# A change to a kernel

A Trainium2 kernel in raw Bass. Each change is traced through the code before it is run; then its result is given, and at the end why.

## The inputs

From the reference program:

~~~python
kernel_name = 'mk_decoder_postln_d1_seqx_r8_f940e2'
~~~

The reference program's inputs, by name, type and shape:

~~~text
x: float32 [16, 128, 256]
fside_S2_0: float32 [128]
ctx_2048: float32 [16, 128, 256]
L0_attn_wq: float32 [256, 256]
L0_attn_wk: float32 [256, 256]
L0_attn_wv: float32 [256, 256]
L0_attn_wo: float32 [256, 256]
L0_attn_fq1_w: float32 [16, 16]
L0_attn_fq1_b: float32 [16]
L0_attn_fq2_w: float32 [16, 16]
L0_attn_fq2_b: float32 [16]
L0_attn_fk1_w: float32 [16, 16]
L0_attn_fk1_b: float32 [16]
L0_attn_fk2_w: float32 [16, 16]
L0_attn_fk2_b: float32 [16]
L0_attn_norm_w: float32 [16]
L0_xattn_k: float32 [16, 256]
L0_ffn_gate_W_packed: int32 [2048, 128]
L0_ffn_gate_scales: float32 [2048, 8]
L0_ffn_up_W_packed: int32 [2048, 128]
L0_ffn_up_scales: float32 [2048, 8]
L0_ffn_down_W_packed: int32 [256, 1024]
L0_ffn_down_scales: float32 [256, 64]
~~~

## The kernel

This version passes the check below. Parts that the changes do not touch are left out, as marked.

~~~python
import concourse.bass as bass
from concourse import mybir
from contextlib import ExitStack
F32 = mybir.dt.float32
F32R = mybir.dt.float32r
I32 = mybir.dt.int32
ALU = mybir.AluOpType
ACT = mybir.ActivationFunctionType
AX = mybir.AxisListType
P = 128
B, S, D = 16, 128, 256
H, DK = 16, 16
NB = 4
G = B // NB
T = NB * S
KT = D // P
HT = 8
CH, CI = 16, 8
F = 2048
NT = F // P
QC = 256
NQ = F // QC
NTOEP = 4
LN_EPS = 1e-5
RMS_EPS = 1e-5
STEPS = 10
def count(eng, sem, per_group, g, k):
    value = per_group * g + k
    if isinstance(value, int) and value <= 0:
        return
    eng.wait_ge(sem, value)
def nothing(*_):
    pass
def decoder_layer(nc, x, xT, ctx, ctxT, wq, wk, wvT, woT, fT, bias, skip, toep,
# ... lines 35 to 38 left out
    xT_v = xT.rearrange("(k p) t -> p k t", p=P)
    ctxT_v = ctxT.rearrange("(k p) t -> p k t", p=P)
    with ExitStack() as stack:
        def sb(name, shape, dt=F32):
            return stack.enter_context(nc.sbuf_tensor(name, shape, dt))
        def sem(name):
            return stack.enter_context(nc.semaphore(name))
# ... lines 46 to 48 left out
        wo_sb = sb("wo_sb", [P, KT, D])
# ... lines 50 to 58 left out
        b_small = sb("b_small", [P, 6])
# ... lines 60 to 62 left out
        with ExitStack() as early:
            def sbe(name, shape, dt=F32):
                return early.enter_context(nc.sbuf_tensor(name, shape, dt))
# ... lines 66 to 69 left out
        xT_lo = sb("xT_lo", [P, KT, T], F32R)
        inter_lo = sb("inter_lo", [P, 2, T], F32R)
        xT_hi = sb("xT_hi", [P, KT, T], F32R)
        x_sb = sb("x_sb", [P, NB, D])
# ... lines 74 to 84 left out
        ctx_sb = sb("ctx_sb", [P, NB, D])
# ... lines 86 to 95 left out
        psum = [stack.enter_context(nc.psum_tensor(f"bank{i}", [P, T], F32)) for i in range(8)]
# ... lines 97 to 100 left out
        def sems(*names):
            return [sem(n) for n in names]
        ld_fold, ld_wo, ld_small, ld_xT, ld_x, ld_ctxT, ld_ctx, stored = sems(
            "ld_fold", "ld_wo", "ld_small", "ld_xT", "ld_x", "ld_ctxT", "ld_ctx", "stored")
        ld_w = sems("ld_w_even", "ld_w_odd")
        ld_toep = sems(*[f"ld_toep{i}" for i in range(NTOEP)])
        fold_mm, proj_mm, v_mm, s_mm, o_mm, ms_mm, rT_mm, wo_mm, x1T_mm = sems(
            "fold_mm", "proj_mm", "v_mm", "s_mm", "o_mm", "ms_mm", "rT_mm", "wo_mm", "x1T_mm")
        y_mm, cT_mm, skip_mm, x2T_mm, gate_mm, up_mm, down_mm = sems(
            "y_mm", "cT_mm", "skip_mm", "x2T_mm", "gate_mm", "up_mm", "down_mm")
        foldhi_ready, foldlo_ready, wvhi_ready, wvlo_ready, xhi_ready, xlo_ready = sems(
            "foldhi_ready", "foldlo_ready", "wvhi_ready", "wvlo_ready", "xhi_ready", "xlo_ready")
        q2_ready, v_ready, sq_ready, wide_ready, rT_ready, x1T_ready = sems(
            "q2_ready", "v_ready", "sq_ready", "wide_ready", "rT_ready", "x1T_ready")
        x2hi_ready, gelu_ready, ihi_ready, relu_ready, whi_ready = sems(
            "x2hi_ready", "gelu_ready", "ihi_ready", "relu_ready", "whi_ready")
        dve_const, bd_ready, qk_ready, sm_ready, on_ready, z_ready, conv_ready = sems(
            "dve_const", "bd_ready", "qk_ready", "sm_ready", "on_ready", "z_ready", "conv_ready")
        ms_ready, newton_step, rms_ready, half_ready, sk_ready, x2lo_ready, inter_ready, ilo_ready = sems(
            "ms_ready", "newton_step", "rms_ready", "half_ready", "sk_ready", "x2lo_ready", "inter_ready", "ilo_ready")
# ... lines 121 to 143 left out
        raw_wk = raw_k[:].rearrange("p k (a n) -> p (k a) n", n=D)[:, 0:KT, :]
        def channels(tile, kt, h):
            return tile[:, kt, :].rearrange("p (b c) -> p b c", c=S)[:, :, h * CI:(h + 1) * CI]
        def pairs(tile, i):
            return tile[:, i, :].rearrange("p (k b j i) -> p k b j i", k=KT, b=NB, i=CI)
        units = [(m, c) for c in range(NQ) for m in range(3)]
        NU = 2 * len(units)
# ... lines 151 to 154 left out
        for n in range(4):
            slots[n] = scores[4 * n:4 * n + 4]
        pause = ("pause", 0)
        slots[4] = [scores[16], ("squares", 0), ("squares", 1)]
        slots[5] = [("sums", 0), ("sums", 1), ("rms", 0)]
        slots[6] = [pause, pause, ("wide", 0)]
        slots[7] = [("factor", 0), pause, pause]
        slots[8] = [("outproj", 0), ("outproj", 1), pause]
        slots[9] = [("norm", 0), pause, ("x1T", 0)]
        slots[10] = [pause, pause, conv[0]]
        for n in range(5):
            slots[11 + n] = conv[3 * n + 1:3 * n + 4]
        def with_piece(name, k):
            return name in ("rms", "factor", "norm") or name == "score" and k % 2 == 1
        SECOND = [(1, 1, 1), (1, 1, 1), (1, 0, 1), (1, 0, 1), (1, 0, 1), (1, 0, 0), (0, 1, 1), (1, 1, 1), (1, 0, 1),
                  (1, 0, 0), (0, 1, 1), (1, 0, 1), (1, 0, 1), (1, 1, 1), (1, 0, 1), (1, 0, 1)]
        START = 3
        FIRST = START + 4 + sum(with_piece(*stage) for slot in slots for stage in slot)
        UNITS_FIRST = FIRST // 2 + 2
        def schedule(eng, turn, front, gate, up, down, unpack):
            pieces = iter(range(NU + 4))
            def beside(times=1):
                for _ in range(times):
                    for n in pieces:
                        unpack(n)
                        break
            def run(g, stages):
                for name, k in stages:
                    if name in front:
                        front[name](g, k)
            def slot(prev, g, s, times=(0, 0, 0)):
                each = -(-len(slots[s]) // 3)
                for i, part in enumerate((gate, up, down)):
                    beside(times[i])
                    part(prev, s)
                    if g is not None:
                        run(g, slots[s][i * each:(i + 1) * each])
            beside(START)
            turn(None, None, 0, lambda pair: beside(1))
            for s in range(NT):
                for stage in slots[s]:
                    run(0, [stage])
                    if with_piece(*stage):
                        beside()
            turn(None, 0, 1, lambda pair: beside(pair // 2))
            for s in range(NT):
                slot(0, 1, s, SECOND[s])
            with eng.Fori(2, G) as g:
                turn(g - 2, g - 1, g)
                for s in range(NT):
                    slot(g - 1, g, s)
            turn(G - 2, G - 1, None)
            for s in range(NT):
                slot(G - 1, None, s)
            turn(G - 1, None, None)
        def spread_waits(eng, g, u):
            mt, hc, b = u // 8, u // 4 % 2, u % 4
            count(eng, qk_ready, 4, g, 2 * mt + 1)
            if u >= 4:
                count(eng, s_mm, 16, g, u - 3)
            elif u < 2:
                count(eng, y_mm, 16, g, 0)
                count(eng, conv_ready, 16, g, 0)
            return mt, hc, b
        block = stack.enter_context(nc.Block())
        @block.sync
        def _(sp):
            def load(g):
                tok, seq = (g * T, g * NB) if isinstance(g, int) else (sp.snap(g * T), sp.snap(g * NB))
                count(sp, v_mm, 2, g, 0)
                sp.dma_start(xT_sb[:], xT_v[:, :, bass.ds(tok, T)]).then_inc(ld_xT, 16)
                if isinstance(g, int):
                    sp.wait_ge(*((z_ready, 16 * g) if g else (fold_mm, 4)))
                else:
                    count(sp, stored, 16, g, -16)
                sp.dma_start(ctxT_sb[:], ctxT_v[:, :, bass.ds(tok, T)]).then_inc(ld_ctxT, 16)
                count(sp, x2_ready, NB, g, 0)
                sp.dma_start(x_sb[:], x_v[:, bass.ds(seq, NB), :]).then_inc(ld_x, 16)
                sp.dma_start(ctx_sb[:], ctx_v[:, bass.ds(seq, NB), :]).then_inc(ld_ctx, 16)
            sp.dma_start(raw_wq, wq.rearrange("(k p) n -> p k n", p=P)).then_inc(ld_fold, 16)
            sp.dma_start(raw_wk, wk.rearrange("(k p) n -> p k n", p=P)).then_inc(ld_fold, 16)
            def fetch(u):
                m, c = units[u]
                codes, scales = packed[m]
                sp.dma_start(raw_w[:, u % 2, :], codes[:, c * QC:(c + 1) * QC]).then_inc(ld_w[u % 2], 16)
                src = scales[:, c * QC:(c + 1) * QC].unsqueeze(1).broadcast_to([HT, P // HT, QC])
                sp.dma_start(raw_s[:, u % 2, :], src).then_inc(ld_w[u % 2], 16)
            fetch(0)
            fetch(1)
            load(0)
            for u in range(2, len(units)):
                if u == UNITS_FIRST:
                    load(1)
                sp.wait_ge(scale_ready, 2 * u - 2)
                fetch(u)
            with sp.Fori(2, G) as g:
                load(g)
            sp.wait_ge(stored, 16 * G)
        @block.gpsimd
        def _(pool):
# ... lines 255 to 263 left out
            masks = ((head_one, HT, DK), (skip_mat, CH, CI))
            for tile, n, w in masks:
                nc.gpsimd.affine_select(out=tile[:], in_=tile[:], compare_op=ALU.is_ge, fill=0.0, base=0,
                                        pattern=[[-w, n], [0, w]], channel_multiplier=1).then_inc(pool_mask, 1)
            pool.wait_ge(pool_mask, 2)
            for tile, n, w in masks:
                nc.gpsimd.affine_select(out=tile[:], in_=tile[:], compare_op=ALU.is_ge, fill=0.0, base=w - 1,
                                        pattern=[[w, n], [0, w]], channel_multiplier=-1).then_inc(const_ready, 1)
            nc.gpsimd.affine_select(out=ident[:], in_=ident[:], compare_op=ALU.not_equal, fill=1.0,
                                    base=0, pattern=[[-1, P]], channel_multiplier=1).then_inc(const_ready, 1)
            nc.gpsimd.affine_select(out=causal[:], in_=causal[:], compare_op=ALU.is_ge, fill=0.0,
                                    base=0, pattern=[[1, P]], channel_multiplier=-1).then_inc(const_ready, 1)
            pool.wait_ge(dve_const, 7)
            def unpack(step):
                n = step - 2
                if n < 0 or n >= NU:
                    return
                pool.wait_ge(relu_ready, 2 * n + 2)
                pool.wait_ge(sum4_ready, n + 1)
                nc.gpsimd.tensor_tensor(relu6[:, n % 2], relu4[:, n % 2], relu6[:, n % 2], ALU.subtract)\
                    .then_inc(sum6_ready, 1)
                pool.wait_ge(sum6_ready, n + 1)
                pool.wait_ge(scale_ready, n + 1)
                if n >= 2:
                    pool.wait_ge(whi_ready, n - 1)
                    pool.wait_ge(wlo_ready, n - 1)
                nc.gpsimd.tensor_tensor(weight[:, n % 2], relu6[:, n % 2], sgn_scale[:, n % 3], ALU.mult)\
                    .then_inc(deq_ready, 1)
            def rstd(g, ln):
                count(pool, ve_ready[ln], 2, g, 2)
                nc.gpsimd.tensor_tensor(ve[:, ln, :], ve[:, ln, :], minus_half[:].broadcast_to([P, NB]),
                                        ALU.pow).then_inc(rstd_ready[ln], 1)
            def spread(g, u):
                mt, hc, b = spread_waits(pool, g, u)
                nc.gpsimd.tensor_tensor(qbd[:, u % 4, :].rearrange("p (h c) -> p h c", c=S),
                                        qT_sb[:, mt, b * S:(b + 1) * S].unsqueeze(1).broadcast_to([P, 4, S]),
                                        head_sel[:, 4 * hc:4 * hc + 4].unsqueeze(2).broadcast_to([P, 4, S]),
                                        ALU.mult).then_inc(spread_ready[1], 1)
            def score(g, u):
                if u + 2 < 16 and u % 2:
                    spread(g, u + 2)
            def norm(g, _):
                rstd(g, 0)
            def x1T(g, _):
                products(g, 0)
            def skip_products(g):
                count(pool, x1_ready, NB, g, NB)
                count(pool, ld_ctx, 16, g, 16)
                count(pool, s_mm, 16, g, 16)
                nc.gpsimd.tensor_tensor(prod_sb[:].rearrange("p k t -> p (k t)"),
                                        x_sb[:].rearrange("p b f -> p (b f)"),
                                        ctx_sb[:].rearrange("p b f -> p (b f)"), ALU.mult).then_inc(prod_ready, 1)
            def conv(g, h):
                if h < CH - 1:
                    products(g, h + 1)
                if h == CH - 2:
                    skip_products(g)
            def products(g, h):
                if h == 0:
                    count(pool, ld_ctxT, 16, g, 16)
                    count(pool, s_mm, 16, g, 16)
                if h >= 2:
                    count(pool, y_mm, 16, g, h - 1)
                for kt in range(KT):
                    if h == 0:
                        count(pool, x1T_ready, 2, g, kt + 1)
                    v_i = channels(x1T_sb, kt, h).unsqueeze(2).broadcast_to([P, NB, CI, CI])
                    c_j = channels(ctxT_sb, kt, h).unsqueeze(3).broadcast_to([P, NB, CI, CI])
                    nc.gpsimd.tensor_tensor(pairs(kv_sb, h % 2)[:, kt], v_i, c_j, ALU.mult).then_inc(kv_ready, 1)
            def turn(done, prev, g, beside=nothing):
                if prev is not None:
                    rstd(prev, 1)
                if g is not None:
                    for pair in range(4):
                        beside(pair)
                    spread(g, 1)
                if done is not None:
                    rstd(done, 2)
                    at = done * NB if isinstance(done, int) else pool.snap(done * NB)
                    count(pool, res_ready, NB, done, NB)
                    pool.dma_start(out_v[:, bass.ds(at, NB), :], res_sb).then_inc(stored, 16)
            schedule(pool, turn, {"score": score, "norm": norm, "x1T": x1T, "conv": conv}, nothing, nothing, nothing, unpack)
        @block.scalar
        def _(act):
            act.dma_start(f_small[:], fT.rearrange("n p e -> p n e")).then_inc(ld_small, 16)
            act.dma_start(b_small[:, 0:5], bias).then_inc(ld_small, 16)
            act.dma_start(skip_sb[:], skip).then_inc(ld_small, 16)
            act.dma_start(wv_sb[:], wvT.rearrange("(k p) n -> p k n", p=P)).then_inc(ld_wo, 16)
            act.dma_start(wo_sb[:], woT.rearrange("(k p) n -> p k n", p=P)).then_inc(ld_wo, 16)
            for i in range(4):
                act.wait_ge(fold_mm, i + 1)
                nc.scalar.activation(fold_hi[:, i].rearrange("p k n -> p (k n)"), fb[i][:, :], ACT.Copy)\
                    .then_inc(foldhi_ready, 1)
            act.wait_ge(ld_wo, 32)
            nc.scalar.activation(wv_hi[:], wv_sb[:], ACT.Copy).then_inc(wvhi_ready, 1)
            act.wait_ge(filled, 8)
            act.wait_ge(bd_ready, 1)
            def unpack(step):
                if 1 <= step <= NU:
                    n = step - 1
                    act.wait_ge(code_ready, n + 1)
                    if n >= 2:
                        act.wait_ge(sum6_ready, n - 1)
                    nc.scalar.activation(relu4[:, n % 2], code[:, n % 3], ACT.Relu, bias=act_bias[:, 0:1],
                                         scale=0.125)\
                        .then_inc(relu_ready, 1)
# ... lines 370 to 373 left out
                if 3 <= step <= NU + 2:
                    q = step - 3
                    act.wait_ge(deq_ready, q + 1)
                    (m, c), w = units[q // 2], q % 2
                    nc.scalar.activation(ffn_hi[:, m, w, c * QC:(c + 1) * QC], weight[:, q % 2], ACT.Copy)\
                        .then_inc(whi_ready, 1)
            def proj(g, p):
                is_q = p % 4 == 0
                count(act, proj_mm, 8, g, p + 1)
                count(act, qk_ready, 4, g, p // 2 - 1)
                if p < 4:
                    count(act, cT_mm, 2, g, 0)
                nc.scalar.activation(gate_q[:, (p // 2) % 2, :], fb[0][:, :], ACT.Identity,
                                     scale=DK ** -0.5 if is_q else 1.0,
                                     bias=b_small[:, 5:6] if is_q else b_small[:, 3:4]).then_inc(q2_ready, 1)
            def vproj(g, j):
                count(act, v_mm, 2, g, j + 1)
                count(act, o_mm, 16, g, 0)
                nc.scalar.activation(
                    v_sb[:, 2 * j:2 * j + 2].rearrange("p b t (w e) -> p (b t) w e", e=DK)[:, :, 0:3:2, :],
                    fb[2 + j][:, :].rearrange("p (n w e) -> p n w e", w=2, e=DK), ACT.Copy).then_inc(v_ready, 1)
            def spread(g, u):
                mt, hc, b = spread_waits(act, g, u)
                for k in range(4):
                    h = 4 * hc + k
                    last = nc.scalar.activation(qbd[:, u % 4, k * P:(k + 1) * P], qT_sb[:, mt, b * S:(b + 1) * S],
                                                ACT.Copy, scale=head_sel[:, h:h + 1])
                last.then_inc(spread_ready[0], 1)
            def score(g, u):
                if u + 2 < 16 and u % 2 == 0:
                    spread(g, u + 2)
            def squares(g, mt):
                count(act, o_mm, 16, g, 8 * mt + 8)
                count(act, spread_ready[0], 8, g, 4 * mt + 4)
                count(act, spread_ready[1], 8, g, 4 * mt + 4)
                nc.scalar.activation(rms_sb[:, mt, :], fb[2 + mt][:, :], ACT.Square).then_inc(sq_ready, 1)
            def wide(g, _):
                count(act, ms_mm, 2, g, 2)
                count(act, rms_ready, 1, g, 1)
                nc.scalar.activation(rms_sb[:].rearrange("p k (n e) -> p (k n) e", e=DK),
                                     inv_rms[:].unsqueeze(2).broadcast_to([P, NB * H, DK]), ACT.Copy)\
                    .then_inc(wide_ready, 1)
            def factor(g, _):
                for mt in range(KT):
                    count(act, rT_mm, 2, g, mt + 1)
                    nc.scalar.activation(fac_sb[:, mt, :], fb[mt][:, :], ACT.Copy).then_inc(rT_ready, 1)
            def x1T(g, _):
                for j in range(KT):
                    count(act, x1T_mm, 2, g, j + 1)
                    nc.scalar.activation(x1T_sb[:, j, :], fb[2 + j][:, :], ACT.Copy).then_inc(x1T_ready, 1)
            def load_filter(g, h):
                if h < NTOEP - 1:
                    count(act, y_mm, 16, g, 0)
                else:
                    count(act, y_mm, 16, g, h - NTOEP + 1)
                act.dma_start(toep_sb[:, h % NTOEP, :], toep[h]).then_inc(ld_toep[h % NTOEP], 16)
            def conv(g, h):
                if h + NTOEP - 1 < CH:
                    load_filter(g, h + NTOEP - 1)
            def norm(g, _):
                for h in range(NTOEP - 1):
                    load_filter(g, h)
            def turn(done, prev, g, beside=nothing):
                if g is not None:
                    for kt in range(KT):
                        count(act, ld_xT, 16, g, 16)
                        nc.scalar.activation(xT_hi[:, kt, :], xT_sb[:, kt, :], ACT.Copy)\
                            .then_inc(xhi_ready, 1)
                    for p in range(0, 8, 2):
                        proj(g, p)
                        beside(p // 2)
                    spread(g, 0)
                    vproj(g, 0)
                if prev is not None:
                    for w in range(2):
                        count(act, x2T_mm, 2, prev, w + 1)
                        nc.scalar.activation(x2T_hi[:, w, :], x2T_ps[w][:, :], ACT.Copy).then_inc(x2hi_ready, 1)
                if g is not None:
                    vproj(g, 1)
            def gelu(g, n):
                count(act, gate_mm, NT, g, n + 1)
                if n >= 2:
                    count(act, down_mm, NT, g, n - 1)
                nc.scalar.activation(inter[:, n % 2, :], gate_ps[:, :], ACT.Gelu_apprx_tanh).then_inc(gelu_ready, 1)
            def inner_hi(g, n):
                count(act, inter_ready, NT, g, n + 1)
                if n >= 2:
                    count(act, down_mm, NT, g, n - 1)
                nc.scalar.activation(inter_hi[:, n % 2, :], inter[:, n % 2, :], ACT.Copy).then_inc(ihi_ready, 1)
            schedule(act, turn, {"score": score, "squares": squares, "wide": wide, "factor": factor, "x1T": x1T,
                                 "norm": norm, "conv": conv},
                     gelu, inner_hi, nothing, unpack)
        @block.vector
        def _(dve):
            dve.wait_ge(ld_small, 48)
            dve.wait_ge(const_ready, 4)
            for i in range(4):
                nc.vector.tensor_tensor(f_bd[:, i, :].rearrange("p (h e) -> p h e", e=DK), head_one[:],
                                        f_small[:, i, :].unsqueeze(1).broadcast_to([P, HT, DK]), ALU.mult)\
                    .then_inc(dve_const, 1)
            nc.vector.tensor_copy(head_sel[:], head_one[:, :, 0]).then_inc(dve_const, 1)
            nc.vector.tensor_scalar(skip_mat[:], skip_mat[:], skip_sb[:, 0:1], None, ALU.mult).then_inc(dve_const, 1)
            nc.vector.tensor_scalar(b_small[:, 5:6], b_small[:, 1:2], DK ** -0.5, None, ALU.mult).then_inc(bd_ready, 1)
            for i in range(4):
                dve.wait_ge(foldhi_ready, i + 1)
                nc.vector.tensor_tensor(fold_lo[:, i].rearrange("p k n -> p (k n)"), fb[i][:, :],
                                        fold_hi[:, i].rearrange("p k n -> p (k n)").bitcast(F32), ALU.subtract)\
                    .then_inc(foldlo_ready, 1)
            dve.wait_ge(ld_wo, 32)
            nc.vector.tensor_scalar(wo_sb[:], wo_sb[:], b_small[:, 4:5], None, ALU.mult).then_inc(dve_const, 1)
            dve.wait_ge(wvhi_ready, 1)
            nc.vector.tensor_tensor(wv_lo[:], wv_sb[:], wv_hi[:].bitcast(F32), ALU.subtract)\
                .then_inc(wvlo_ready, 1)
            dve.wait_ge(dve_const, 7)
            def unpack(n):
                if 2 <= n <= NU + 1:
                    q = n - 2
                    dve.wait_ge(relu_ready, 2 * q + 1)
                    nc.vector.scalar_tensor_tensor(relu4[:, q % 2], code[:, q % 3], -0.125, relu4[:, q % 2],
                                                   ALU.mult, ALU.subtract).then_inc(sum4_ready, 1)
                if n >= 4:
                    q = n - 4
                    (m, c), w = units[q // 2], q % 2
                    dve.wait_ge(whi_ready, q + 1)
                    nc.vector.tensor_tensor(ffn_lo[:, m, w, c * QC:(c + 1) * QC], weight[:, q % 2],
                                            ffn_hi[:, m, w, c * QC:(c + 1) * QC].bitcast(F32), ALU.subtract)\
                        .then_inc(wlo_ready, 1)
                if n < NU:
# ... lines 502 to 511 left out
                    nc.vector.scalar_tensor_tensor(sgn_scale[:, n % 3], sgn_scale[:, n % 3].bitcast(I32), 4.0, raw_s[:, u % 2],
                                                   ALU.subtract, ALU.mult).then_inc(scale_ready, 1)
            def proj(g, p):
                mt, is_q = p // 4, p % 4 == 1
                count(dve, proj_mm, 8, g, p + 1)
                count(dve, q2_ready, 4, g, p // 2 + 1)
                if is_q:
                    count(dve, on_ready, 2, g, 0)
                else:
                    count(dve, skip_mm, 2, g, 0)
                nc.vector.scalar_tensor_tensor((qT_sb if is_q else kT_sb)[:, mt, :], fb[1][:, :],
                                               b_small[:, 0:1] if is_q else b_small[:, 2:3],
                                               gate_q[:, (p // 2) % 2, :], ALU.add, ALU.mult).then_inc(qk_ready, 1)
            def score(g, u):
                if u == 16:
                    return
                count(dve, s_mm, 16, g, u + 1)
                count(dve, o_mm, 16, g, u - 1)
                nc.vector.tensor_tensor(sc_sb[:, u % 2], fb[u % 2][:, :].rearrange("p (h c) -> p h c", c=P),
                                        causal[:].unsqueeze(1).broadcast_to([P, 4, P]), ALU.mult).then_inc(sm_ready, 1)
            def rms(g, _):
                count(dve, ms_mm, 2, g, 2)
                if not isinstance(g, int) or g:
                    count(dve, wide_ready, 1, g, 0)
                nc.vector.tensor_scalar(mean_sq[:], fb[0][:, 0:NB * H], 1.0 / DK, RMS_EPS, ALU.mult, ALU.add)\
                    .then_inc(ms_ready, 1)
                count(dve, ms_ready, 1, g, 1)
# ... lines 539 to 541 left out
                nc.vector.tensor_scalar(inv_rms[:].bitcast(I32), newton[:].bitcast(I32), -1, 0x5f3759df,
                                        ALU.mult, ALU.add).then_inc(newton_step, 1)
                for i in range(3):
                    count(dve, newton_step, STEPS, g, 3 * i + 2)
                    nc.vector.tensor_tensor(newton[:], inv_rms[:], inv_rms[:], ALU.mult).then_inc(newton_step, 1)
                    count(dve, newton_step, STEPS, g, 3 * i + 3)
                    nc.vector.scalar_tensor_tensor(newton[:], newton[:], -0.5, mean_sq[:], ALU.mult, ALU.mult)\
                        .then_inc(newton_step, 1)
                    count(dve, newton_step, STEPS, g, 3 * i + 4)
                    nc.vector.scalar_tensor_tensor(inv_rms[:], newton[:], 1.5, inv_rms[:], ALU.add, ALU.mult)\
                        .then_inc(rms_ready if i == 2 else newton_step, 1)
            def factor(g, _):
                count(dve, o_mm, 16, g, 16)
                for mt in range(KT):
                    count(dve, rT_ready, 2, g, mt + 1)
                    nc.vector.tensor_tensor(o_sb[:, mt, :], fb[2 + mt][:, :], fac_sb[:, mt, :], ALU.mult)\
                        .then_inc(on_ready, 1)
            def stats(g, ln, tile, j):
                for b in (2 * j, 2 * j + 1):
                    if b == 2:
                        count(dve, st_ready[ln], NB, g, 2)
                    nc.vector.bn_stats(st[:, ln, b, :], tile[:, b, :]).then_inc(st_ready[ln], 1)
                if j == 0:
                    return
                for b in (0, 1):
                    nc.vector.bn_aggr(mv[:, ln, b, :], st[:, ln, b, :]).then_inc(mv_ready[ln], 1)
                count(dve, st_ready[ln], NB, g, 4)
                count(dve, mv_ready[ln], NB, g, 2)
                nc.vector.tensor_scalar(ve[:, ln, 0:2], mv[:, ln, 0:2, 1], LN_EPS, None, ALU.add).then_inc(ve_ready[ln], 1)
                for b in (2, 3):
                    nc.vector.bn_aggr(mv[:, ln, b, :], st[:, ln, b, :]).then_inc(mv_ready[ln], 1)
            def normalise(g, ln, tile, into):
                count(dve, mv_ready[ln], NB, g, NB)
                nc.vector.tensor_scalar(ve[:, ln, 2:4], mv[:, ln, 2:4, 1], LN_EPS, None, ALU.add).then_inc(ve_ready[ln], 1)
                count(dve, rstd_ready[ln], 1, g, 1)
                for b in range(NB):
                    nc.vector.tensor_scalar(into[:, b, :], tile[:, b, :], mv[:, ln, b, 0:1], ve[:, ln, b:b + 1],
                                            ALU.subtract, ALU.mult).then_inc(ln_ready[ln], 1)
            def outproj(g, j):
                count(dve, wo_mm, 2, g, j + 1)
                count(dve, ld_x, 16, g, 16)
                both = x_sb[:, 2 * j:2 * j + 2].rearrange("p b f -> p (b f)")
                nc.vector.tensor_tensor(both, fb[j][:, :], both, ALU.add).then_inc(y_ready[0], 1)
                count(dve, y_ready[0], 2, g, j + 1)
                stats(g, 0, x_sb, j)
            def norm(g, _):
                normalise(g, 0, x_sb, x_sb)
            def conv(g, h):
                if h:
                    conv_sum(g, h - 1)
            def conv_sum(g, h):
                count(dve, y_mm, 16, g, h + 1)
                count(dve, ld_ctxT, 16, g, 16)
                if h >= 2:
                    count(dve, conv_ready, 16, g, h - 1)
                for lt in range(KT):
                    c_i = channels(ctxT_sb, lt, h).unsqueeze(2).broadcast_to([P, NB, CI, CI])
                    last = nc.vector.tensor_tensor(pairs(z_sb, h % 2)[:, lt],
                                                   fb[h % 2][:, :].rearrange("p (k b j i) -> p k b j i", k=KT, b=NB, i=CI)[:, lt],
                                                   c_i, ALU.mult)
                last.then_inc(z_ready, 1)
                count(dve, z_ready, 16, g, h + 1)
                nc.vector.tensor_reduce(conv_sb[:, :, :, h * CI:(h + 1) * CI], pairs(z_sb, h % 2), AX.X, ALU.add)\
                    .then_inc(conv_ready, 1)
            def x2_half(g, j):
                both = x_sb[:, 2 * j:2 * j + 2].rearrange("p b f -> p (b f)")
                ctx2 = ctx_sb[:, 2 * j:2 * j + 2].rearrange("p b f -> p (b f)")
                count(dve, skip_mm, 2, g, j + 1)
                nc.vector.tensor_tensor(ctx2, skip_ps[j][:, :], ctx2, ALU.mult).then_inc(sk_ready, 1)
                count(dve, cT_mm, 2, g, j + 1)
                nc.vector.tensor_tensor(both, fb[2 + j][:, :], both, ALU.add).then_inc(half_ready, 1)
                count(dve, half_ready, 2, g, j + 1)
                count(dve, sk_ready, 2, g, j + 1)
                nc.vector.tensor_tensor(both, both, ctx2, ALU.add).then_inc(y_ready[1], 1)
                count(dve, y_ready[1], 2, g, j + 1)
                stats(g, 1, x_sb, j)
            def total(done, prev):
                if prev is None:
                    dve.wait_ge(stored, 16 * done)
                count(dve, down_mm, NT, done, NT)
                for j in range(2):
                    nc.vector.tensor_tensor(res_sb[:, 2 * j:2 * j + 2].rearrange("p b f -> p (b f)"), down_ps[j][:, :],
                                            x2_sb[:, 2 * j:2 * j + 2].rearrange("p b f -> p (b f)"), ALU.add)\
                        .then_inc(y_ready[2], 1)
            def turn(done, prev, g, beside=nothing):
                if prev is not None:
                    conv_sum(prev, CH - 1)
                if g is not None:
                    for kt in range(KT):
                        count(dve, xhi_ready, 2, g, kt + 1)
                        nc.vector.tensor_tensor(xT_lo[:, kt, :], xT_sb[:, kt, :],
                                                xT_hi[:, kt, :].bitcast(F32), ALU.subtract).then_inc(xlo_ready, 1)
                if done is not None:
                    total(done, prev)
                if prev is not None:
                    x2_half(prev, 0)
                if g is not None:
                    proj(g, 1)
                    beside(0)
                if prev is not None:
                    x2_half(prev, 1)
                if g is not None:
                    proj(g, 3)
                    beside(1)
                if prev is not None:
                    if done is not None:
                        count(dve, y_ready[2], 2, done, 2)
                    normalise(prev, 1, x_sb, x2_sb)
                if g is not None:
                    proj(g, 5)
                    beside(2)
                    proj(g, 7)
                    beside(3)
                if done is not None:
                    count(dve, y_ready[2], 2, done, 2)
                    stats(done, 2, res_sb, 0)
                    stats(done, 2, res_sb, 1)
                if prev is not None:
                    for w in range(2):
                        count(dve, x2hi_ready, 2, prev, w + 1)
                        nc.vector.tensor_tensor(x2T_lo[:, w, :], x2T_ps[w][:, :], x2T_hi[:, w, :].bitcast(F32),
                                                ALU.subtract).then_inc(x2lo_ready, 1)
                if done is not None:
                    normalise(done, 2, res_sb, res_sb)
            def split(g, n):
                count(dve, ihi_ready, NT, g, n + 1)
                if n >= 2:
                    count(dve, down_mm, NT, g, n - 1)
                nc.vector.tensor_tensor(inter_lo[:, n % 2, :], inter[:, n % 2, :], inter_hi[:, n % 2, :].bitcast(F32),
                                        ALU.subtract).then_inc(ilo_ready, 1)
            def inner(g, n):
                count(dve, up_mm, NT, g, n + 1)
                count(dve, gelu_ready, NT, g, n + 1)
                nc.vector.tensor_tensor(inter[:, n % 2, :], up_ps[:, :], inter[:, n % 2, :], ALU.mult).then_inc(inter_ready, 1)
            schedule(dve, turn, {"score": score, "rms": rms, "factor": factor, "outproj": outproj, "norm": norm,
                                 "conv": conv}, nothing, inner, split, unpack)
        @block.tensor
        def _(pe):
            pe.wait_ge(ld_fold, 32)
            pe.wait_ge(dve_const, 4)
            for i in range(4):
                raw = raw_wq if i < 2 else raw_wk
                for kt in range(KT):
                    for mt in range(KT):
                        at = kt * D + mt * P
                        last = nc.tensor.matmul(fb[i][:, at:at + P], raw[:, mt, kt * P:(kt + 1) * P], f_bd[:, i, :],
                                                start=True, stop=True)
                last.then_inc(fold_mm, 1)
            pe.wait_ge(ld_wo, 32)
            pe.wait_ge(dve_const, 7)
            def split_mm(ps, w_hi, w_lo, x_hi, x_lo, start, stop):
                nc.tensor.matmul(ps, w_hi, x_lo, start=start, stop=False, skip_group_check=True)
                nc.tensor.matmul(ps, w_lo, x_hi, start=False, stop=False, skip_group_check=True)
                return nc.tensor.matmul(ps, w_hi, x_hi, start=False, stop=stop, skip_group_check=True)
            def proj(g, p):
                mt, is_k, first = p // 4, p % 4 // 2, p % 2
                if p == 0:
                    count(pe, z_ready, 16, g, 0)
                if isinstance(g, int) and g == 0:
                    pe.wait_ge(foldlo_ready, 2 if p < 2 else 4)
                if first:
                    count(pe, qk_ready, 4, g, p // 2)
                else:
                    count(pe, q2_ready, 4, g, p // 2)
                i = 2 * is_k + (0 if first else 1)
                cols = slice(mt * P, (mt + 1) * P)
                for kt in range(KT):
                    if p == 0:
                        count(pe, xlo_ready, 2, g, kt + 1)
                    last = split_mm(fb[first][:, :], fold_hi[:, i, kt, cols], fold_lo[:, i, kt, cols],
                                    xT_hi[:, kt, :], xT_lo[:, kt, :], kt == 0, kt == KT - 1)
                last.then_inc(proj_mm, 1)
            def vproj(g, j):
                if j == 0:
                    count(pe, half_ready, 2, g, 0)
                    if isinstance(g, int) and g == 0:
                        pe.wait_ge(wvlo_ready, 1)
                for b in (2 * j, 2 * j + 1):
                    for kt in range(KT):
                        toks = slice(b * S, (b + 1) * S)
                        last = split_mm(fb[2 + j][:, (b % 2) * D:(b % 2 + 1) * D], xT_hi[:, kt, toks],
                                        xT_lo[:, kt, toks], wv_hi[:, kt, :], wv_lo[:, kt, :],
                                        kt == 0, kt == KT - 1)
                last.then_inc(v_mm, 1)
            def score(g, u):
                if u < 16:
# ... lines 728 to 748 left out
            def sums(g, mt):
                count(pe, sm_ready, 16, g, 16)
                count(pe, sq_ready, 2, g, mt + 1)
                for b in range(NB):
                    at = b * H + mt * HT
                    last = nc.tensor.matmul(fb[0][:, at:at + HT], rms_sb[:, mt, b * S:(b + 1) * S], head_sel[:],
                                            start=True, stop=True)
                last.then_inc(ms_mm, 1)
            def factor(g, _):
                count(pe, wide_ready, 1, g, 1)
                wide = rms_sb[:].rearrange("p k t -> p (k t)")
                for mt in range(KT):
                    for b in range(NB):
                        at = b * D + mt * P
                        last = nc.tensor.transpose(fb[mt][:, b * S:(b + 1) * S], wide[:, at:at + P], ident[:])
                    last.then_inc(rT_mm, 1)
            def outproj(g, j):
                count(pe, on_ready, 2, g, 2)
                for b in (2 * j, 2 * j + 1):
                    for kt in range(KT):
                        last = nc.tensor.matmul(fb[j][:, (b % 2) * D:(b % 2 + 1) * D],
                                                o_sb[:, kt, b * S:(b + 1) * S], wo_sb[:, kt, :],
                                                start=kt == 0, stop=kt == KT - 1)
                last.then_inc(wo_mm, 1)
            def x1T(g, _):
                for b in range(NB):
                    count(pe, x1_ready, NB, g, b + 1)
                    for j in range(KT):
                        last = nc.tensor.transpose(fb[2 + j][:, b * S:(b + 1) * S], x_sb[:, b, j * P:(j + 1) * P],
                                                   ident[:])
                        if b == NB - 1:
                            last.then_inc(x1T_mm, 1)
            def conv(g, h):
                count(pe, ld_toep[h % NTOEP], 16 * CH // NTOEP, g, 16 * (h // NTOEP + 1))
                count(pe, kv_ready, 32, g, 2 * h + 1)
                if h >= 2:
                    count(pe, z_ready, 16, g, h - 1)
                n = NB * CI * CI
                diag, off = toep_sb[:, h % NTOEP, 0:P], toep_sb[:, h % NTOEP, P:2 * P]
                kv = kv_sb[:, h % 2, :]
                nc.tensor.matmul(fb[h % 2][:, 0:n], diag, kv[:, 0:n], start=True, stop=True)
                nc.tensor.matmul(fb[h % 2][:, n:2 * n], off, kv[:, 0:n], start=True, stop=False)
                count(pe, kv_ready, 32, g, 2 * h + 2)
                nc.tensor.matmul(fb[h % 2][:, n:2 * n], diag, kv[:, n:2 * n], start=False, stop=True).then_inc(y_mm, 1)
            def conv_out(g):
                count(pe, prod_ready, 1, g, 1)
                for j in range(2):
                    nc.tensor.matmul(skip_ps[j][:, :], skip_mat[:].rearrange("p h i -> p (h i)"), prod_sb[:, j, :],
                                     start=True, stop=True).then_inc(skip_mm, 1)
                count(pe, conv_ready, 16, g, 16)
                for j in range(2):
                    for b in (2 * j, 2 * j + 1):
                        for lt in range(KT):
                            at = (b % 2) * D + lt * P
                            last = nc.tensor.transpose(fb[2 + j][:, at:at + P], conv_sb[:, lt, b, :], ident[:])
                    last.then_inc(cT_mm, 1)
            def x2T(g):
                count(pe, sk_ready, 2, g, 2)
                for b in range(NB):
                    count(pe, x2_ready, NB, g, b + 1)
                    for w in range(2):
                        last = nc.tensor.transpose(x2T_ps[w][:, b * S:(b + 1) * S], x2_sb[:, b, w::2], ident[:])
                        if b == NB - 1:
                            last.then_inc(x2T_mm, 1)
            def turn(done, prev, g, beside=nothing):
                if done is not None:
                    down(done, NT - 1)
                if prev is not None:
                    conv_out(prev)
                if g is not None:
                    for p in range(8):
                        proj(g, p)
                    vproj(g, 0)
                if prev is not None:
                    x2T(prev)
                if g is not None:
                    vproj(g, 1)
            def weights_ready(g, n, m):
                if isinstance(g, int) and g == 0 and n % 2 == 0:
                    pe.wait_ge(wlo_ready, 2 * (3 * (n // 2) + m))
            def down(g, n):
                weights_ready(g, n, 3)
                count(pe, ihi_ready, NT, g, n + 1)
                count(pe, ilo_ready, NT, g, n + 1)
                cols = slice(n // 2 * D, (n // 2 + 1) * D)
                for b in range(NB):
                    toks = slice(b * S, (b + 1) * S)
                    last = split_mm(down_ps[b // 2][:, (b % 2) * D:(b % 2 + 1) * D],
                                    inter_hi[:, n % 2, toks], inter_lo[:, n % 2, toks],
                                    ffn_hi[:, 2, n % 2, cols], ffn_lo[:, 2, n % 2, cols],
                                    n == 0 and b % 2 == 0, n == NT - 1)
                last.then_inc(down_mm, 1)
            def times_x2(g, n, m, ps, free, done):
                weights_ready(g, n, m + 1)
                if n:
                    count(pe, free, NT, g, n)
                cols = slice(n * P, (n + 1) * P)
                for w in range(2):
                    if n == 0 and m == 0:
                        count(pe, x2hi_ready, 2, g, w + 1)
                        count(pe, x2lo_ready, 2, g, w + 1)
                    last = split_mm(ps[:, :], ffn_hi[:, m, w, cols], ffn_lo[:, m, w, cols],
                                    x2T_hi[:, w, :], x2T_lo[:, w, :], w == 0, w == 1)
                last.then_inc(done, 1)
            def gate(g, n):
                times_x2(g, n, 0, gate_ps, gelu_ready, gate_mm)
            def up(g, n):
                times_x2(g, n, 1, up_ps, inter_ready, up_mm)
            def down_before(g, n):
                if n:
                    down(g, n - 1)
            schedule(pe, turn, {"score": score, "sums": sums, "factor": factor, "outproj": outproj, "x1T": x1T,
                                "conv": conv}, gate, up, down_before, nothing)
def kernel(**inputs):
# ... lines 863 to 870 left out
    def by_input(packed):
        t = packed.reshape(NT // 2, P, 2, -1).transpose(3, 0, 2, 1)
        return t.reshape(t.shape[0], -1)
    def down_rows(packed):
        t = packed.T.reshape(NT // 2, -1, D).transpose(1, 0, 2)
        return t.reshape(t.shape[0], -1)
    arrays = {
# ... lines 878 to 885 left out
        "fT": np.stack([np.tile(a[f"attn_{n}_w"].T, (heads, 1)) for n in ("fq1", "fq2", "fk1", "fk2")]),
        "bias": np.stack([np.tile(a[n], heads) for n in ("attn_fq1_b", "attn_fq2_b", "attn_fk1_b", "attn_fk2_b",
# ... lines 888 to 899 left out
    aps = {n: nc.dram_tensor(f"in_{n}", v.shape, mybir.dt.from_np(v.dtype), kind="ExternalInput").ap()
           for n, v in arrays.items()}
    out = nc.dram_tensor("out_0", (B, S, D), F32, kind="ExternalOutput").ap()
# ... lines 903 to 906 left out
~~~

## The check

Each version is built for the chip and then run in the instruction-level simulator with its race detector on. The run must end, and the outputs must be finite and agree with the reference within bounds. A version can fail by a data race, a semaphore race, a deadlock, NaN or inf, wrong values, a read of memory that it has not written, or a refusal by the build. The simulator fills memory that was never written with NaN and refuses most reads of bytes that still belong to an earlier tile.

## Change 1, to the kernel above

~~~diff
--- before.py
+++ after.py
@@ -168,7 +168,7 @@
             return name in ("rms", "factor", "norm") or name == "score" and k % 2 == 1
         SECOND = [(1, 1, 1), (1, 1, 1), (1, 0, 1), (1, 0, 1), (1, 0, 1), (1, 0, 0), (0, 1, 1), (1, 1, 1), (1, 0, 1),
                   (1, 0, 0), (0, 1, 1), (1, 0, 1), (1, 0, 1), (1, 1, 1), (1, 0, 1), (1, 0, 1)]
-        START = 3
+        START = 1
         FIRST = START + 4 + sum(with_piece(*stage) for slot in slots for stage in slot)
         UNITS_FIRST = FIRST // 2 + 2
         def schedule(eng, turn, front, gate, up, down, unpack):
@@ -219,10 +219,13 @@
         block = stack.enter_context(nc.Block())
         @block.sync
         def _(sp):
+            def load_xT(g, tok):
+                count(sp, v_mm, 2, g, 0)
+                sp.dma_start(xT_sb[:], xT_v[:, :, bass.ds(tok, T)]).then_inc(ld_xT, 16)
             def load(g):
                 tok, seq = (g * T, g * NB) if isinstance(g, int) else (sp.snap(g * T), sp.snap(g * NB))
-                count(sp, v_mm, 2, g, 0)
-                sp.dma_start(xT_sb[:], xT_v[:, :, bass.ds(tok, T)]).then_inc(ld_xT, 16)
+                if not isinstance(g, int) or g:
+                    load_xT(g, tok)
                 if isinstance(g, int):
                     sp.wait_ge(*((z_ready, 16 * g) if g else (fold_mm, 4)))
                 else:
@@ -233,6 +236,7 @@
                 sp.dma_start(ctx_sb[:], ctx_v[:, bass.ds(seq, NB), :]).then_inc(ld_ctx, 16)
             sp.dma_start(raw_wq, wq.rearrange("(k p) n -> p k n", p=P)).then_inc(ld_fold, 16)
             sp.dma_start(raw_wk, wk.rearrange("(k p) n -> p k n", p=P)).then_inc(ld_fold, 16)
+            load_xT(0, 0)
             def fetch(u):
                 m, c = units[u]
                 codes, scales = packed[m]
@@ -345,12 +349,19 @@
             schedule(pool, turn, {"score": score, "norm": norm, "x1T": x1T, "conv": conv}, nothing, nothing, nothing, unpack)
         @block.scalar
         def _(act):
+            def split_x(g):
+                for kt in range(KT):
+                    count(act, ld_xT, 16, g, 16)
+                    nc.scalar.activation(xT_hi[:, kt, :], xT_sb[:, kt, :], ACT.Copy)\
+                        .then_inc(xhi_ready, 1)
             act.dma_start(f_small[:], fT.rearrange("n p e -> p n e")).then_inc(ld_small, 16)
             act.dma_start(b_small[:, 0:5], bias).then_inc(ld_small, 16)
             act.dma_start(skip_sb[:], skip).then_inc(ld_small, 16)
             act.dma_start(wv_sb[:], wvT.rearrange("(k p) n -> p k n", p=P)).then_inc(ld_wo, 16)
             act.dma_start(wo_sb[:], woT.rearrange("(k p) n -> p k n", p=P)).then_inc(ld_wo, 16)
             for i in range(4):
+                if i == 2:
+                    split_x(0)
                 act.wait_ge(fold_mm, i + 1)
                 nc.scalar.activation(fold_hi[:, i].rearrange("p k n -> p (k n)"), fb[i][:, :], ACT.Copy)\
                     .then_inc(foldhi_ready, 1)
@@ -435,10 +446,8 @@
                     load_filter(g, h)
             def turn(done, prev, g, beside=nothing):
                 if g is not None:
-                    for kt in range(KT):
-                        count(act, ld_xT, 16, g, 16)
-                        nc.scalar.activation(xT_hi[:, kt, :], xT_sb[:, kt, :], ACT.Copy)\
-                            .then_inc(xhi_ready, 1)
+                    if not isinstance(g, int) or g:
+                        split_x(g)
                     for p in range(0, 8, 2):
                         proj(g, p)
                         beside(p // 2)
@@ -465,6 +474,11 @@
                      gelu, inner_hi, nothing, unpack)
         @block.vector
         def _(dve):
+            def split_x(g):
+                for kt in range(KT):
+                    count(dve, xhi_ready, 2, g, kt + 1)
+                    nc.vector.tensor_tensor(xT_lo[:, kt, :], xT_sb[:, kt, :],
+                                            xT_hi[:, kt, :].bitcast(F32), ALU.subtract).then_inc(xlo_ready, 1)
             dve.wait_ge(ld_small, 48)
             dve.wait_ge(const_ready, 4)
             for i in range(4):
@@ -474,13 +488,15 @@
             nc.vector.tensor_copy(head_sel[:], head_one[:, :, 0]).then_inc(dve_const, 1)
             nc.vector.tensor_scalar(skip_mat[:], skip_mat[:], skip_sb[:, 0:1], None, ALU.mult).then_inc(dve_const, 1)
             nc.vector.tensor_scalar(b_small[:, 5:6], b_small[:, 1:2], DK ** -0.5, None, ALU.mult).then_inc(bd_ready, 1)
+            dve.wait_ge(ld_wo, 32)
+            nc.vector.tensor_scalar(wo_sb[:], wo_sb[:], b_small[:, 4:5], None, ALU.mult).then_inc(dve_const, 1)
             for i in range(4):
+                if i == 2:
+                    split_x(0)
                 dve.wait_ge(foldhi_ready, i + 1)
                 nc.vector.tensor_tensor(fold_lo[:, i].rearrange("p k n -> p (k n)"), fb[i][:, :],
                                         fold_hi[:, i].rearrange("p k n -> p (k n)").bitcast(F32), ALU.subtract)\
                     .then_inc(foldlo_ready, 1)
-            dve.wait_ge(ld_wo, 32)
-            nc.vector.tensor_scalar(wo_sb[:], wo_sb[:], b_small[:, 4:5], None, ALU.mult).then_inc(dve_const, 1)
             dve.wait_ge(wvhi_ready, 1)
             nc.vector.tensor_tensor(wv_lo[:], wv_sb[:], wv_hi[:].bitcast(F32), ALU.subtract)\
                 .then_inc(wvlo_ready, 1)
@@ -627,10 +643,8 @@
                 if prev is not None:
                     conv_sum(prev, CH - 1)
                 if g is not None:
-                    for kt in range(KT):
-                        count(dve, xhi_ready, 2, g, kt + 1)
-                        nc.vector.tensor_tensor(xT_lo[:, kt, :], xT_sb[:, kt, :],
-                                                xT_hi[:, kt, :].bitcast(F32), ALU.subtract).then_inc(xlo_ready, 1)
+                    if not isinstance(g, int) or g:
+                        split_x(g)
                 if done is not None:
                     total(done, prev)
                 if prev is not None:
~~~

### Trace

1. The diff, hunk by hunk.
 - `START = 3` becomes `START = 1`. This alters `FIRST`, `UNITS_FIRST` and the number of unpack pieces issued before any later point on Pool, ACT and DVE.
 - SP: `load_xT` is split out of `load`. Group 0's copy into `xT_sb` now follows the two fold loads; semaphore `ld_xT`.
 - ACT: `split_x` writes `xT_hi` from `xT_sb` and increments `xhi_ready`. Group 0's call sits before fold copy i = 2.
 - ACT `turn`: the old loop becomes a guarded `split_x(g)`.
 - DVE: `split_x` writes `xT_lo` and increments `xlo_ready`. Group 0's call sits before fold i = 2.
 - DVE: the `wo_sb` scaling, with `ld_wo` and `dve_const`, moves before the fold loop.
 - DVE `turn`: the same guard.

2. SP move. For g = 0, `count(sp, v_mm, 2, g, 0)` has value 0 and returns, so `xT_sb` was loaded without a wait before and is now. No compute instruction touches `xT_sb` earlier. `load(0)` skips `load_xT`, so `ld_xT` receives 16 once per group: group 0 waits for 16, group 1 for 32. For symbolic g, `not isinstance(g, int)` holds and the load is kept. The count is consistent.

3. ACT and DVE moves. `split_x(0)` gives `xhi_ready` 2 and `xlo_ready` 2. The guard skips g = 0 in `turn`, so each group still adds two. PE's `count(pe, xlo_ready, 2, g, kt + 1)` stays right. Is there a cycle in the prologue? ACT i = 2 waits for `ld_xT` 16, which depends on no engine. DVE waits for `xhi_ready` 1 and 2 after ACT's fold copies 0 and 1, which need `fold_mm` 1 and 2. PE needs only `ld_fold` and `dve_const` 4, which DVE gives first. PE later needs `dve_const` 7: 4 + 1 + 1 from the setup, and `wo_sb` as the seventh, behind a DMA wait only. The prologue advances.

4. `wo_sb` scaling. It reads `b_small[:, 4:5]`, covered by `ld_small` 48, and `wo_sb`, covered by `ld_wo` 32. PE reads `wo_sb` after `dve_const` 7. Later DVE reads of `wv_sb` stay covered by the earlier `ld_wo` wait. This one is sound.

5. Memory under `xT_hi` and `xT_lo`. These are allocated right after the `early` stack, so they may lie over buffers freed from it. Its tensors are in left-out lines. `xT_lo` is now written before PE's fold matmuls 2 and 3 are known to be done and before `wv_sb` is read into `wv_hi` and `wv_lo`. If `f_bd` or `wv_sb` lay there, this would be a race. The printed lines do not settle it, so it remains a possible fault.

6. Pieces with `START` 1. `pieces = iter(range(NU + 4))`; units number 8 × 3 = 24, so NU = 48 and there are 52 pieces. `with_piece` covers the odd scores 1, 3, ..., 15 (8) plus rms, factor and norm, so 11. The definition of `scores` is left out; the slices `scores[4 * n:4 * n + 4]`, `scores[16]` and DVE's `if u == 16` indicate k = 0..16. So `FIRST` = 1 + 4 + 11 = 16 (18 before), and `UNITS_FIRST` = 10 (11 before). `turn(None, 0, 1, lambda pair: beside(pair // 2))` adds 0 + 0 + 1 + 1 = 2. The slots therefore start with 18 pieces issued. The `SECOND` sums are 3,3,2,2,2,1,2,3,2,1,2,2,2,3,2,2 = 34, for a total of 52. Every piece is still issued, but the order against the consumers has to be checked.

7. SP side of the new `UNITS_FIRST`. `load(1)` precedes `fetch(10)`, so units 0..9 cover conversion steps n = 0..19. `load(1)` needs `v_mm` 2, `z_ready` 16 and `x2_ready` NB, reached on DVE by `normalise(prev, 1, ...)` in the second turn. DVE issues piece 16 afterwards, in `beside(2)`, and that uses unit 8. No cycle there.

8. What does PE need, and when? For group 0 and even n, `pe.wait_ge(wlo_ready, 2 * (3 * (n // 2) + m))`: gate passes m = 1, up m = 2, down m = 3. With n = 2k the counts are 6k + 2, 6k + 4 and 6k + 6. DVE emits `wlo_ready` at piece n >= 4 with q = n - 4. After P pieces the last is P - 1, so at most P - 4 increments have been issued.
 In `slot` DVE does `beside(times[0])`, the first third of stages, `beside(times[1])`, then `inner(prev, s)`, which begins `count(dve, up_mm, NT, g, n + 1)`. Every piece that up(s) needs must precede that wait on DVE. Thus P after the second entry must be at least 6k + 8.

9. Trips. Pieces at the end of slots 0..13: 21, 24, 26, 28, 30, 31, 33, 36, 38, 39, 41, 43, 45, 48.
 - s = 0: 18 + 1 + 1 = 20, need 8. Enough.
 - s = 6 (k = 3): 31 + 0 + 1 = 32, need 26. Enough.
 - s = 8 (k = 4): 36 + 1 + 0 = 37, need 32. Enough.
 - s = 10 (k = 5): 39 + 0 + 1 = 40, need 38. Enough.
 - s = 12 (k = 6): 43 + 1 + 0 = 44, need 44. Exactly enough.
 - s = 14 (k = 7): 48 + 1 + 0 = 49, need 50. One short.

10. The last trip in detail. `SECOND[14]` is (1, 0, 1). When DVE reaches `inner(0, 14)`, pieces 0..48 have been issued; the last subtraction is q = 44, so `wlo_ready` can reach 45. DVE waits for `up_mm` 15. PE's `up(0, 14)` calls `weights_ready(0, 14, 2)` and waits for `wlo_ready` 2 × (21 + 2) = 46. Only DVE's piece 49 gives the 46th, and it is issued in `beside(times[2])`, after `inner(0, 14)` on the same in-order queue. Can another instruction provide either count? `wlo_ready` is incremented only in DVE's `unpack`, and `up_mm` only by PE's `up`. The lines left out of `unpack` lie in the later `n < NU` part, which n = 48 and 49 do not enter. With `START` 3, P was 51 and the count 47, so 46 was met. Here the cycle closes.

11. Weighing. The pairing counts in the moved split are right and the operands are unchanged. The possible overlap of `xT_lo` with early buffers would be met sooner, as a data race, but rests on unseen allocations. The cycle between DVE's `inner(0, 14)` and PE's `up(0, 14)` follows from the printed counts on every schedule. The forecast is a deadlock in the second turn's slot 14, with a race in the prologue as the lesser alternative.

Verdict before the run: it deadlocks (chance of passing: 8 in 100).

### Result

The version deadlocked.

~~~text
DeadlockException: Deadlock detected!
simulate(): machine quiescent with 6 timeline(s) still parked — deadlock:
  Core 0: PE waits for DVE, DVE waits for PE.
  The program has branches, so an instruction said to be still to come may never run.
  Core 0: PE is stuck at I-5061 (EventSemaphore, just before kernel.py:707): wlo_ready (Sem166) is 45 and must be >= 46. DVE I-3095 (TensorTensor, kernel.py:514) would add 1, but comes 7 instructions after I-3083, where DVE is stuck; 2 more instructions would add to it.
  Core 0: DVE is stuck at I-3083 (EventSemaphore, just before kernel.py:689): up_mm (Sem128) is 14 and must be >= 15. PE I-5067 (Matmult, kernel.py:709) would add 1, but comes 6 instructions after I-5061, where PE is stuck; 33 more instructions would add to it.
  Core 0: PL is stuck at I-709 (TensorTensor, kernel.py:287): sum4_ready (Sem165) is 47 and must be >= 48. DVE I-3093 (TensorScalarPtr, kernel.py:508) would add 1, but comes 6 instructions after I-3083, where DVE is stuck.
  Core 0: SP is stuck at I-154 (DMACopy, kernel.py:233): stored (Sem107) is 0 and must be >= 16. PL I-768 (DMACopy, kernel.py:348) would add 16, but comes 24 instructions after I-709, where PL is stuck; 2 more instructions would add to it.
  Core 0: ACT is stuck at I-1562 (EventSemaphore, just before kernel.py:471): inter_ready (Sem160) is 14 and must be >= 15. DVE I-3084 (TensorTensor, kernel.py:689) would add 1, but comes 1 instruction after I-3083, where DVE is stuck; 33 more instructions would add to it.
~~~

## Trying a fix

Steps 9 and 10 found this. PE's `wlo_ready` 45 of 46 is `up(0, 14)`; DVE's `up_mm` 14 of 15 is `inner(0, 14)`, with piece 49 behind it. Piece 49 must come before `inner`; retiming only `SECOND[14]` supplies it and keeps `START = 1`.

~~~diff
--- before.py
+++ after.py
@@ -168,5 +168,5 @@
             return name in ("rms", "factor", "norm") or name == "score" and k % 2 == 1
         SECOND = [(1, 1, 1), (1, 1, 1), (1, 0, 1), (1, 0, 1), (1, 0, 1), (1, 0, 0), (0, 1, 1), (1, 1, 1), (1, 0, 1),
-                  (1, 0, 0), (0, 1, 1), (1, 0, 1), (1, 0, 1), (1, 1, 1), (1, 0, 1), (1, 0, 1)]
+                  (1, 0, 0), (0, 1, 1), (1, 0, 1), (1, 0, 1), (1, 1, 1), (1, 1, 0), (1, 0, 1)]
         START = 1
         FIRST = START + 4 + sum(with_piece(*stage) for slot in slots for stage in slot)
~~~

Before `inner(0, 14)` DVE now issues 48 + 1 + 1 = 50 pieces, so `wlo_ready` reaches 46. The sum of `SECOND` stays 34 and all 52 pieces are issued; `down(0, 14)` needs 48, met in slot 15 before `split(0, 15)`. ACT and Pool take the same order, and their pieces 48 and 49 need nothing beyond that point. An unseen buffer overlap or a later fault remains the risk, but the run passed the prologue without a race. Chance of passing: 91 in 100.

The patched version passed the check.

The run confirms that the cycle is gone and that the check finds no other fault, though nothing was run on a chip. The patch cures the fault with no new wait and keeps `START = 1` and the moved split. It gives up only the place of piece 49, which now precedes `inner(0, 14)`, with no margin: 50 pieces issued, 50 needed. A 0 turned to 1 in an earlier `SECOND` entry would also supply it.

## Why change 1 failed

The rule is that an increment must not stand on its in-order queue behind a wait that needs, through another engine, that same increment. It comes from the code's own counts: the pieces issued before each `inner(0, n)` with even n must number at least 3n + 8. Before the change, the two extra pieces of `START = 3` protected slot 14. A chip would hang too: the Trainium skill's page on debugging hangs names an unsatisfiable set of semaphore waits as a cause, and these waits depend on no timing.

The trace in hindsight. The forecast was right, and by the reported cause. Steps 9 and 10 decided it, and their totals hold when recounted. Step 6 rests partly on the left-out definition of `scores`; the 11 paired stages that it derives are borne out by the count that the failing run reported.

The doubt in step 5, that `xT_lo` might lie over early buffers, rested on left-out allocations. The patched version keeps the moved split and passes with the race detector on, so no such race shows in the simulator. The lesser alternative of the forecast, a race in the prologue, did not occur.

To carry over. When a change reduces how many interleaved work pieces are issued up front, recount for every later slot whether the pieces that a consumer's wait needs are issued on their queue before the wait that depends on that consumer.
